# GRU over time feeding a top-2 mixture of experts, residual add

A Trainium2 kernel in Tile, and a series of changes to it. Each change is traced through the code, then its result is given.

The kernel runs 256 GRU steps as 32 blocks of eight. Each pair of steps shares one of three PSUM banks in `gates`: the scalar engine copies the biases in, the tensor engine adds the input and recurrent products, and the scalar and vector engines form the new state. For the first 28 blocks, `Route` agents pick two experts per token, `Chunk` agents scatter token rows into DRAM slots, `Slab` agents run one expert on 128 slots and `Combine` agents gather two results per token; the last four blocks use the dense `Moe` agent. Agents advance by one age per step, so their work is interleaved with the recurrence. `Pinned` calls `keep_in_program_order` on each engine's instructions, tile tracking orders shared data, and manual edges order the scatters and loads on `x_slots`.

## The reference

~~~python
import numpy as np
import jax
import jax.numpy as jnp
def _softmax(x, axis=-1):
    return jax.nn.softmax(x, axis=axis)
def _gelu(x):
    return jax.nn.gelu(x, approximate=True)
def _silu(x):
    return jax.nn.silu(x)
def _sigmoid(x):
    return jax.nn.sigmoid(x)
def _layernorm(x, axis=-1, eps=1e-05):
    m = jnp.mean(x, axis=axis, keepdims=True)
    v = jnp.var(x, axis=axis, keepdims=True)
    return (x - m) / jnp.sqrt(v + eps)
def _scatter_add(tgt, idx, src, axis=0):
    return tgt.at[idx].add(src)
def _segment_sum(src, seg, n):
    return jax.ops.segment_sum(src, seg, n)
kernel_name = 'mk_adaln_ffn_d1_seqx_r4_f74301'
def setup_inputs(seed: int=0):
    np.random.seed(seed)
    _w = jnp.asarray
    def _rec_inputs():
        import jax
        import jax.numpy as jnp
        _rk = jax.random.key(seed)
        x = -1.394e-06 + 0.9999 * jax.random.normal(jax.random.fold_in(_rk, 1), (16, 256, 512), jnp.float32)
        _lenS = 256 - jax.random.randint(jax.random.fold_in(_rk, 7), (16,), 0, max(1, 256 // 4) + 1, jnp.int32)
        _lenS2 = 256 - jax.random.randint(jax.random.fold_in(_rk, 8), (16,), 0, max(1, 256 // 4) + 1, jnp.int32)
        cond_2048 = -0.00499425 + 1.0058 * jax.random.normal(jax.random.fold_in(_rk, 11), (16, 512), jnp.float32)
        return (x, cond_2048)
    x, cond_2048 = _rec_inputs()
    def _L0_cond_setup():
        import jax, jax.numpy as jnp
        import numpy as np
        B, T, D = (16, 128, 512)
        key = jax.random.key(seed)
        k0, k1, k2, k3 = jax.random.split(key, 4)
        scale = 1.0 / np.sqrt(D)
        return {'initial_state': jax.random.normal(k0, (B, D), jnp.float32), 'inputs': jax.random.normal(k1, (B, T, D), jnp.float32), 'W_ih': jax.random.normal(k2, (D, 3 * D), jnp.float32) * scale, 'W_hh': jax.random.normal(k3, (D, 3 * D), jnp.float32) * scale, 'b_ih': jnp.zeros((3 * D,), jnp.float32), 'b_hh': jnp.zeros((3 * D,), jnp.float32)}
    _L0_cond_all = _L0_cond_setup()
    _L0_cond_in = {k: v for k, v in _L0_cond_all.items() if k in ('W_ih', 'W_hh', 'b_ih', 'b_hh')}
    del _L0_cond_all
    def _L0_ffn_setup():
        import jax, jax.numpy as jnp
        import numpy as np
        IN_F, OUT_F = (512, 512)
        N_EXPERTS, RANK, TOP_K = (8, 128, 2)
        key = jax.random.key(seed)
        k_x, k_r, k_a, k_b = jax.random.split(key, 4)
        hidden_states = jax.random.normal(k_x, (4, 1024, IN_F), dtype=jnp.float32)
        router_w = jax.random.normal(k_r, (IN_F, N_EXPERTS), dtype=jnp.float32) * IN_F ** (-0.5)
        Wa = jax.random.normal(k_a, (N_EXPERTS, IN_F, RANK), dtype=jnp.float32) * IN_F ** (-0.5)
        Wb = jax.random.normal(k_b, (N_EXPERTS, RANK, OUT_F), dtype=jnp.float32) * RANK ** (-0.5)
        return {'hidden_states': hidden_states, 'router_w': router_w, 'Wa': Wa, 'Wb': Wb}
    _L0_ffn_all = _L0_ffn_setup()
    _L0_ffn_in = {k: v for k, v in _L0_ffn_all.items() if k in ('router_w', 'Wa', 'Wb')}
    del _L0_ffn_all
    return {'x': x, 'cond_2048': cond_2048, 'L0_cond_W_ih': _L0_cond_in['W_ih'], 'L0_cond_W_hh': _L0_cond_in['W_hh'], 'L0_cond_b_ih': _L0_cond_in['b_ih'], 'L0_cond_b_hh': _L0_cond_in['b_hh'], 'L0_ffn_router_w': _L0_ffn_in['router_w'], 'L0_ffn_Wa': _L0_ffn_in['Wa'], 'L0_ffn_Wb': _L0_ffn_in['Wb']}
def reference(x, cond_2048, L0_cond_W_ih, L0_cond_W_hh, L0_cond_b_ih, L0_cond_b_hh, L0_ffn_router_w, L0_ffn_Wa, L0_ffn_Wb):
    import jax
    import jax.numpy as jnp
    def _L0_cond_ref(initial_state, inputs, W_ih, W_hh, b_ih, b_hh):
        import jax, jax.numpy as jnp
        import numpy as np
        B, T, D = (16, 128, 512)
        def cell(h, x):
            gi = x @ W_ih + b_ih
            gh = h @ W_hh + b_hh
            i_r, i_z, i_n = jnp.split(gi, 3, axis=-1)
            h_r, h_z, h_n = jnp.split(gh, 3, axis=-1)
            r = jax.nn.sigmoid(i_r + h_r)
            z = jax.nn.sigmoid(i_z + h_z)
            n = jnp.tanh(i_n + r * h_n)
            h_new = (1.0 - z) * n + z * h
            return (h_new, h_new)
        xs = jnp.swapaxes(inputs, 0, 1)
        _, hs = jax.lax.scan(cell, initial_state, xs)
        return jnp.swapaxes(hs, 0, 1)
    def _L0_ffn_ref(hidden_states, router_w, Wa, Wb):
        import jax, jax.numpy as jnp
        import numpy as np
        IN_F, OUT_F = (512, 512)
        N_EXPERTS, RANK, TOP_K = (8, 128, 2)
        B, S, D = hidden_states.shape
        x = hidden_states.reshape(-1, D)
        norm = jnp.maximum(jnp.linalg.norm(x, axis=-1, keepdims=True), 1e-12)
        router_logits = x / norm @ router_w
        routing_weights = jax.nn.softmax(router_logits.astype(jnp.float32), axis=-1)
        rw, selected_experts = jax.lax.top_k(routing_weights, TOP_K)
        rw = rw / jnp.sum(rw, axis=-1, keepdims=True)
        rw = rw.astype(hidden_states.dtype)
        combine = jnp.sum(jax.nn.one_hot(selected_experts, N_EXPERTS, dtype=rw.dtype) * rw[..., None], axis=1)
        out = jnp.zeros((x.shape[0], OUT_F), dtype=hidden_states.dtype)
        for e in range(N_EXPERTS):
            out = out + combine[:, e, None] * (x @ Wa[e] @ Wb[e])
        return out.reshape(B, S, OUT_F)
    x = x + _L0_ffn_ref(_L0_cond_ref(cond_2048, x, L0_cond_W_ih, L0_cond_W_hh, L0_cond_b_ih, L0_cond_b_hh), L0_ffn_router_w, L0_ffn_Wa, L0_ffn_Wb)
    return x
_drawn_inputs = setup_inputs
def setup_inputs(seed=0):
    import zlib
    import numpy as np
    out = dict(_drawn_inputs(seed))
    spreads = {'L0_cond_b_ih': (0.0, 0.1), 'L0_cond_b_hh': (0.0, 0.1)}
    factors = {}
    for name, (base, spread) in spreads.items():
        noise = np.random.default_rng([zlib.crc32(name.encode()), seed]).standard_normal(out[name].shape)
        drawn = base * np.exp(spread * noise) if base else spread * noise
        out[name] = jnp.asarray(drawn.astype(out[name].dtype))
    for name, factor in factors.items():
        out[name] = (out[name] * factor).astype(out[name].dtype)
    return out
~~~

## The kernel

This version passes the check below.

~~~python
from contextlib import ExitStack
import concourse.bass as bass
import concourse.tile as tile
from concourse import mybir
from concourse.masks import make_identity, make_upper_triangular
from concourse._compat import with_exitstack
FP = mybir.dt.float32
I32 = mybir.dt.int32
SYNC = mybir.DependencyInfo(
    mybir.DependencyClass.Sync, mybir.DependencyReason.DATA
)
AF = mybir.ActivationFunctionType
ALU = mybir.AluOpType
AX = mybir.AxisListType
PSUM = bass.MemoryType.PSUM
P = 128
TS = 8
NG = 3
CHUNKS = [6, 9, 7, 4, 2]
LAG = 11
class Pinned:
    def __init__(self, tc, engine):
        self.tc, self.engine = tc, engine
    def __getattr__(self, op):
        call = getattr(self.engine, op)
        def pinned(*args, **kwargs):
            return self.tc.keep_in_program_order(call(*args, **kwargs))
        return pinned
@with_exitstack
def gru_moe_kernel(
    ctx: ExitStack,
    tc: tile.TileContext,
    x: bass.AP,
    cond: bass.AP,
    w_ih: bass.AP,
    w_hh: bass.AP,
    b_ih: bass.AP,
    b_hh: bass.AP,
    router_w: bass.AP,
    wa: bass.AP,
    wb: bass.AP,
    out: bass.AP,
):
    nc = tc.nc
    pe, dve, act = (Pinned(tc, e) for e in (nc.tensor, nc.vector, nc.scalar))
    pool, sp = (Pinned(tc, e) for e in (nc.gpsimd, nc.sync))
    B, T, D = x.shape
    E, _, R = wa.shape
    NJ = D // P
    NQ = P // 32
    NB = T // TS
    NM = TS // 2
    G = 3 * D
    HE = E // 2
    const = ctx.enter_context(tc.tile_pool(name="const", bufs=1))
    xp = ctx.enter_context(tc.tile_pool(name="xp", bufs=3))
    xtp = ctx.enter_context(tc.tile_pool(name="xtp", bufs=3))
    stp = ctx.enter_context(tc.tile_pool(name="stp", bufs=3))
    rwp = ctx.enter_context(tc.tile_pool(name="rwp", bufs=2))
    chk = ctx.enter_context(tc.tile_pool(name="chk", bufs=2))
    slb = ctx.enter_context(tc.tile_pool(name="slb", bufs=3))
    dram = ctx.enter_context(
        tc.tile_pool(name="dram", bufs=2, space=bass.MemoryType.DRAM)
    )
    dramc = ctx.enter_context(
        tc.tile_pool(name="dramc", bufs=1, space=bass.MemoryType.DRAM)
    )
    moe = ctx.enter_context(tc.tile_pool(name="moe", bufs=2))
    ps_g = ctx.enter_context(tc.tile_pool(name="ps_g", bufs=1, space=PSUM))
    ps_b = ctx.enter_context(tc.tile_pool(name="ps_b", bufs=4, space=PSUM))
    ps_r = ctx.enter_context(tc.tile_pool(name="ps_r", bufs=1, space=PSUM))
    def big(name):
        return ps_b.tile([P, 512], FP, tag="big", name=name)
    xs = {}
    def load_x(i):
        xt = xp.tile([P, NM, P], FP, tag="x", name=f"x_{i}")
        for j in range(NJ):
            for s in range(2):
                p0 = 32 * j + 16 * s
                sp.dma_start(
                    xt[p0 : p0 + B],
                    x[:, i * TS + s : (i + 1) * TS : 2, j * P : (j + 1) * P],
                )
        xs[i] = xt
    load_x(0)
    h0 = const.tile([P, P], FP, name="h0")
    dve.memset(h0, 0.0)
    for j in range(NJ):
        act.dma_start(
            h0[32 * j + 16 : 32 * j + 32, :], cond[:, j * P : (j + 1) * P]
        )
    bias = const.tile([P, 4, P], FP, name="bias")
    bhh = const.tile([P, 2, P], FP, name="bhh")
    for j in range(NJ):
        q32 = slice(32 * j, 32 * j + 32)
        bi = b_ih.rearrange("(g j d) -> j g d", g=3, j=NJ)[j]
        bh = b_hh.rearrange("(g j d) -> j g d", g=3, j=NJ)[j]
        act.dma_start(bias[q32, 1:4, :], bi[None].broadcast_to([32, 3, P]))
        act.dma_start(bhh[q32], bh[None, 0:2].broadcast_to([32, 2, P]))
        act.dma_start(bias[q32, 0:1, :], bh[None, 2:3].broadcast_to([32, 1, P]))
    wih = const.tile([P, NQ, G], FP, name="wih")
    for j in range(NJ):
        sp.dma_start(
            wih[32 * j : 32 * j + 32, :, :],
            w_ih[j * P : (j + 1) * P, :].rearrange("(q c) n -> c q n", c=32),
        )
    whh = const.tile([P, NQ, G], FP, name="whh")
    for j in range(NJ):
        src = w_hh[j * P : (j + 1) * P, :].rearrange("(q c) n -> c q n", c=32)
        sp.dma_start(whh[32 * j : 32 * j + 32, :, D:G], src[:, :, 0 : 2 * D])
        sp.dma_start(whh[32 * j : 32 * j + 32, :, 0:D], src[:, :, 2 * D : G])
    load_x(1)
    wr_sb = const.tile([P, NQ, E], FP, name="wr_sb")
    wa_sb = const.tile([P, NQ, E, R], FP, name="wa_sb")
    for j in range(NJ):
        sp.dma_start(
            wr_sb[32 * j : 32 * j + 32, :, :],
            router_w[j * P : (j + 1) * P, :].rearrange("(q c) e -> c q e", c=32),
        )
        for q in range(NQ):
            d0 = j * P + q * 32
            sp.dma_start(
                wa_sb[32 * j : 32 * j + 32, q, :, :],
                wa[:, d0 : d0 + 32, :].rearrange("e c r -> c e r"),
            )
    wb_sb = const.tile([P, E, D], FP, name="wb_sb")
    sp.dma_start(wb_sb, wb.rearrange("e r f -> r e f"))
    wa_rows = dramc.tile([E * P, NQ * R], FP, name="wa_rows")
    for e in range(E):
        sp.dma_start(
            wa_rows[e * P : (e + 1) * P, :].rearrange("p (q r) -> p q r", q=NQ),
            wa_sb[:, :, e, :],
        )
    wb_rows = wb.rearrange("e r f -> (e r) f")
    zero = const.tile([P, 512], FP, name="zero")
    pool.memset(zero, 0.0)
    ones = const.tile([P, 1], FP, name="ones")
    pool.memset(ones, 1.0)
    half = const.tile([P, 1], FP, name="half")
    pool.memset(half, 0.5)
    ident = const.tile([P, P], FP, name="ident")
    make_identity(nc, ident)
    upper = const.tile([P, P], FP, name="upper")
    make_upper_triangular(nc, upper, val=1.0, diag=False)
    ones_sq = const.tile([P, P], FP, name="ones_sq")
    pool.memset(ones_sq, 1.0)
    KM = max(CHUNKS)
    SM = max((2 * P * k + (P - 1) * E) // P for k in CHUNKS)
    pages = const.tile([P, KM], FP, name="pages")
    for k in range(KM):
        pool.memset(pages[:, k : k + 1], float(P * k))
    count = const.tile([P, SM], FP, name="count")
    for k in range(SM):
        pool.memset(count[:, k : k + 1], float(k))
    before = const.tile([P, E, E], FP, name="before")
    pool.memset(before, 0.0)
    for e in range(1, E):
        pool.memset(before[:, e, 0:e], 1.0)
    x_slots, x_users = [], []
    for n in range(2):
        xd = dramc.tile([SM * P, D], FP, name=f"x_slots_{n}")
        fill = sp.dma_start(
            xd.rearrange("(p k) f -> p k f", p=P),
            zero[:, None, :].broadcast_to([P, SM, D]),
        ).ins
        x_slots.append(xd)
        x_users.append([fill.name])
    pidx_i = const.tile([P, 1], I32, name="pidx_i")
    pool.iota(pidx_i, pattern=[[0, 1]], base=0, channel_multiplier=1)
    pidx = const.tile([P, 1], FP, name="pidx")
    pool.tensor_copy(pidx, pidx_i)
    hists = []
    for n in range(3):
        hist = const.tile([P, TS, NQ, 48], FP, name=f"hist_{n}")
        pool.memset(hist, 0.0)
        hists.append(hist)
    gates = []
    for n in range(NG):
        g = ps_g.tile([P, 512], FP, name=f"g_{n}")
        for j in range(NJ):
            pe.matmul(
                g[32 * j : 32 * j + 32, :], lhsT=zero[:, 0:32], rhs=zero,
                start=True, stop=True,
            )
        gates.append(g)
    xts = {}
    seeds = []
    def seed(m):
        if m < T // 2:
            ins = act.copy(gates[m % NG], bias.rearrange("p g d -> p (g d)")).ins
            if seeds:
                tc.add_manual_dep(ins, seeds[-1].name, SYNC, reason="seen")
            seeds.append(ins)
    def trans_x(m):
        if m < T // 2:
            xt = xtp.tile([P, NQ, 32], FP, tag="xT", name=f"xT_{m}")
            dve.transpose(
                xt.rearrange("p q c -> p (q c)"), xs[m // NM][:, m % NM, :]
            )
            xts[m] = xt
    def gate_in(m, q, seen=None):
        for j in range(NJ):
            ins = pe.matmul(
                gates[m % NG][32 * j : 32 * j + 32, P:512].rearrange(
                    "p (g d) -> p g d", g=3
                ),
                lhsT=xts[m][:, q, :],
                rhs=wih[:, q, :].rearrange("p (g j d) -> p g j d", g=3, j=NJ)[
                    :, :, j, :
                ],
                start=False,
                stop=(q == NQ - 1),
                skip_group_check=True,
            ).ins
            if seen is not None and j == 0:
                tc.add_manual_dep(ins, seen.name, SYNC, reason="seen")
    def softmax(i, lg, nrm):
        rn = moe.tile([P, 1], FP, tag="rn", name=f"rn_{i}")
        dve.tensor_scalar_max(rn, nrm, 1e-12)
        dve.reciprocal(rn, rn)
        ls = moe.tile([P, E], FP, tag="ls", name=f"ls_{i}")
        dve.tensor_scalar_mul(ls, lg[:, 0:E], rn)
        mx = moe.tile([P, 1], FP, tag="mx", name=f"mx_{i}")
        dve.reduce_max(mx, ls, axis=AX.X)
        dve.tensor_scalar_mul(mx, mx, -1.0)
        ex = moe.tile([P, E], FP, tag="ex", name=f"ex_{i}")
        sm = moe.tile([P, 1], FP, tag="sm", name=f"sm_{i}")
        act.activation(ex, ls, AF.Exp, bias=mx, accum_out=sm)
        return ex, sm
    def top2(i, ex, sm, mask, cb):
        pr = moe.tile([P, 14], FP, tag="pr", name=f"pr_{i}")
        pool.memset(pr[:, E:14], 2.0)
        rs = moe.tile([P, 1], FP, tag="rs", name=f"rs_{i}")
        dve.reciprocal(rs, sm)
        dve.tensor_scalar_mul(pr[:, 0:E], ex, rs)
        m8 = moe.tile([P, 8], FP, tag="m8", name=f"m8_{i}")
        dve.max(m8, pr)
        rp = moe.tile([P, 14], FP, tag="rp", name=f"rp_{i}")
        dve.match_replace(rp, m8, pr, -1.0)
        s2 = moe.tile([P, 1], FP, tag="s2", name=f"s2_{i}")
        dve.tensor_add(s2, m8[:, 6:7], m8[:, 7:8])
        dve.reciprocal(s2, s2)
        dve.tensor_scalar(mask, rp[:, 0:E], 0.0, None, ALU.is_lt)
        dve.scalar_tensor_tensor(cb, pr[:, 0:E], s2, mask, ALU.mult, ALU.mult)
    class Chunk:
        def __init__(self, c, k):
            self.c, self.k = c, k
            self.n_slabs = (2 * P * k + (P - 1) * E) // P
            self.mask = chk.tile([P, KM + 1, E], FP, tag="mask", name=f"mask_{c}")
            self.pre = chk.tile([P, KM + 1, E], FP, tag="pre", name=f"pre_{c}")
            self.cb = chk.tile([P, KM, E], FP, tag="cb", name=f"cb_{c}")
            pool.memset(self.pre[:, 0, :], 0.0)
            pool.memset(self.mask[:, k, :], 0.0)
            self.x = x_slots[c % 2]
            self.y = dramc.tile([self.n_slabs * P, D], FP, name=f"y_slots_{c}")
            self.rows = []
            self.scatters, self.loads = [], []
        def ranks(self):
            c, k = self.c, self.k
            ps = ps_r.tile([P, 512], FP, tag="rt", name=f"rank_{c}")
            n = k * E
            pe.matmul(
                ps[:, 0 : n + E], lhsT=ones_sq,
                rhs=self.pre[:, 0 : k + 1, :].rearrange("p k e -> p (k e)"),
                start=True, stop=False,
            )
            pe.matmul(
                ps[:, 0 : n + E], lhsT=upper,
                rhs=self.mask[:, 0 : k + 1, :].rearrange("p k e -> p (k e)"),
                start=False, stop=True,
            )
            self.rank = chk.tile([P, KM + 1, E], FP, tag="rank", name=f"rk_{c}")
            dve.tensor_copy(
                self.rank[:, 0 : k + 1, :].rearrange("p k e -> p (k e)"),
                ps[:, 0 : n + E],
            )
        def places(self):
            c, k, S = self.c, self.k, self.n_slabs
            full = chk.tile([P, E, KM], FP, tag="full", name=f"full_{c}")
            dve.tensor_tensor(
                full[:, :, 0:k],
                self.rank[:, k, :, None].broadcast_to([P, E, k]),
                pages[:, None, 0:k].broadcast_to([P, E, k]),
                ALU.is_gt,
            )
            t8 = chk.tile([P, E], FP, tag="t8", name=f"t8_{c}")
            dve.reduce_sum(t8, full[:, :, 0:k], axis=AX.X)
            tri = chk.tile([P, E, E], FP, tag="tri", name=f"tri_{c}")
            dve.tensor_tensor(
                tri, before, t8[:, None, :].broadcast_to([P, E, E]), ALU.mult
            )
            first = chk.tile([P, E], FP, tag="first", name=f"first_{c}")
            dve.reduce_sum(first, tri, axis=AX.X)
            slot = chk.tile([P, KM, E], FP, tag="slot", name=f"slot_{c}")
            sv = slot[:, 0:k, :]
            dve.scalar_tensor_tensor(
                sv, first[:, None, :].broadcast_to([P, k, E]), float(P),
                self.rank[:, 0:k, :], ALU.mult, ALU.add,
            )
            dve.scalar_tensor_tensor(
                sv, sv, 1.0, self.mask[:, 0:k, :], ALU.add, ALU.mult
            )
            self.hi = chk.tile([P, KM], FP, tag="hi", name=f"hi_{c}")
            dve.reduce_max(self.hi[:, 0:k], sv, axis=AX.X)
            lo = chk.tile([P, KM], FP, tag="lo", name=f"lo_{c}")
            dve.reduce_sum(lo[:, 0:k], sv, axis=AX.X)
            dve.tensor_sub(lo[:, 0:k], lo[:, 0:k], self.hi[:, 0:k])
            self.idx = []
            for v, what in ((self.hi, "ihi"), (lo, "ilo")):
                ix = chk.tile([P, KM], I32, tag=what, bufs=3, name=f"{what}_{c}")
                dve.tensor_scalar(
                    ix[:, 0:k], v[:, 0:k], -1.0, 0.0, ALU.add, ALU.max
                )
                self.idx.append(ix)
            self.t8, self.first, self.sv = t8, first, sv
        def experts(self):
            c, k, S = self.c, self.k, self.n_slabs
            end = chk.tile([P, E], FP, tag="end", name=f"end_{c}")
            dve.tensor_add(end, self.first, self.t8)
            past = chk.tile([P, SM, E - 1], FP, tag="past", name=f"past_{c}")
            dve.tensor_tensor(
                past[:, 0:S, :],
                end[:, None, 0 : E - 1].broadcast_to([P, S, E - 1]),
                count[:, 0:S, None].broadcast_to([P, S, E - 1]),
                ALU.is_le,
            )
            ef = chk.tile([P, SM], FP, tag="ef", name=f"ef_{c}")
            dve.reduce_sum(ef[:, 0:S], past[:, 0:S, :], axis=AX.X)
            self.wrow = chk.tile([P, SM], I32, tag="wrow", name=f"wrow_{c}")
            dve.tensor_scalar(
                self.wrow[:, 0:S], ef[:, 0:S], float(P), pidx, ALU.mult, ALU.add
            )
            eq = chk.tile([P, KM, E], FP, tag="eq", name=f"eq_{c}")
            dve.tensor_tensor(
                eq[:, 0:k, :], self.sv,
                self.hi[:, 0:k, None].broadcast_to([P, k, E]), ALU.is_equal,
            )
            dve.tensor_mul(eq[:, 0:k, :], eq[:, 0:k, :], self.cb[:, 0:k, :])
            whi = chk.tile([P, KM], FP, tag="whi", bufs=3, name=f"whi_{c}")
            dve.reduce_sum(whi[:, 0:k], eq[:, 0:k, :], axis=AX.X)
            wlo = chk.tile([P, KM], FP, tag="wlo", bufs=3, name=f"wlo_{c}")
            dve.reduce_sum(wlo[:, 0:k], self.cb[:, 0:k, :], axis=AX.X)
            dve.tensor_sub(wlo[:, 0:k], wlo[:, 0:k], whi[:, 0:k])
            self.w = [whi, wlo]
        def fetch(self, k):
            ht = moe.tile([P, D], FP, tag="ht2", bufs=2, name=f"ht2_{self.c}_{k}")
            sp.dma_start(ht, self.rows[k].rearrange("b t d -> (b t) d"))
            self.ht = getattr(self, "ht", {})
            self.ht[k] = ht
        def scatter(self, k):
            for ix in self.idx:
                ins = pool.indirect_dma_start(
                    out=self.x[:, :],
                    out_offset=bass.IndirectOffsetOnAxis(ap=ix[:, k : k + 1], axis=0),
                    in_=self.ht[k][:, :],
                    in_offset=None,
                    bounds_check=SM * P - 1,
                    oob_is_err=False,
                ).ins
                key = f"scatter_{self.c}"
                if self.scatters:
                    tc.declare_no_dep(ins, group=key, reason="different slots")
                tc.add_to_no_dep_group(key, ins)
                for name in x_users[self.c % 2]:
                    tc.add_manual_dep(ins, name, SYNC, reason="slots")
                self.scatters.append(ins.name)
        def tables(self):
            k = self.k
            PE = [[] for _ in range(6)] + [[("ranks",)]]
            AFTER = [[] for _ in range(7)]
            AFTER[6] = [("places",), ("fetch", 0), ("fetch", 1)]
            AFTER.append([("experts",)] + [("scatter", 0), ("scatter", 1)])
            for n in range(2, k, 2):
                AFTER[-1] += [("fetch", m) for m in (n, n + 1) if m < k]
                AFTER.append([("scatter", m) for m in (n, n + 1) if m < k])
            PE += [[] for _ in range(len(AFTER) - len(PE))]
            self.PE, self.AFTER = PE, AFTER
    class Route:
        def __init__(self, i, hist, rows, chunk, k):
            self.i, self.hist, self.rows = i, hist, rows
            self.chunk, self.k = chunk, k
        def keep(self):
            hd = dram.tile([B, TS, D], FP, tag="H", bufs=14, name=f"H_{self.i}")
            for j in range(NJ):
                for s in range(2):
                    p0 = 32 * j + 16 * s
                    sp.dma_start(
                        hd[:, s:TS:2, j * P : (j + 1) * P],
                        self.rows[p0 : p0 + B, s:TS:2, :],
                    )
            self.chunk.rows.append(hd)
        def fetch(self):
            self.ht = moe.tile([P, D], FP, tag="ht", name=f"ht_{self.i}")
            sp.dma_start(
                self.ht, self.chunk.rows[self.k].rearrange("b t d -> (b t) d")
            )
        def logits(self):
            rt = ps_r.tile([P, 512], FP, tag="rt", name=f"rt_{self.i}")
            for q in range(NQ):
                pe.matmul(
                    rt[:, 0:E],
                    lhsT=self.hc[:, q, :], rhs=wr_sb[:, q, :],
                    start=(q == 0), stop=(q == NQ - 1),
                )
            self.rt = rt
        def gather(self):
            self.hc = moe.tile([P, NQ, P], FP, tag="hc", name=f"hc_{self.i}")
            for q in range(NQ):
                pool.tensor_copy(
                    self.hc[:, q, :].rearrange("p (b t) -> p b t", t=TS),
                    self.hist[:, :, q, 16:32].rearrange("p t b -> p b t"),
                )
        def soft0(self):
            self.lg = moe.tile([P, E], FP, tag="lgs", name=f"lg_{self.i}")
            dve.tensor_copy(self.lg, self.rt[:, 0:E])
        def norm(self):
            i = self.i
            ss = moe.tile([P, 1], FP, tag="ss", name=f"ss_{i}")
            act.activation(self.ht, self.ht, AF.Square, accum_out=ss)
            self.nrm = moe.tile([P, 1], FP, tag="nrm", name=f"nrm_{i}")
            pool.tensor_tensor(self.nrm, ss, half, ALU.pow)
        def soft1(self):
            self.ex, self.sm = softmax(self.i, self.lg, self.nrm)
        def soft2(self):
            ch, k = self.chunk, self.k
            top2(self.i, self.ex, self.sm, ch.mask[:, k, :], ch.cb[:, k, :])
            pool.tensor_add(ch.pre[:, k + 1, :], ch.pre[:, k, :], ch.mask[:, k, :])
        PE = [[], [("logits",)], [], [], [], []]
        AFTER = [
            [("keep",), ("gather",)],
            [("fetch",), ("soft0",)],
            [],
            [("norm",)],
            [("soft1",)],
            [("soft2",)],
        ]
    class Slab:
        def __init__(self, chunk, n):
            self.chunk, self.n = chunk, n
            self.name = f"{chunk.c}_{n}"
        def load(self):
            n, ch = self.n, self.chunk
            self.xg = slb.tile([P, P // 32, P], FP, tag="xg", name=f"xg_{self.name}")
            for j in range(NJ):
                ins = sp.dma_start(
                    self.xg[32 * j : 32 * j + 32],
                    ch.x[n * P : (n + 1) * P, j * P : (j + 1) * P].rearrange(
                        "(g s) d -> s g d", s=32
                    ),
                ).ins
                for name in ch.scatters:
                    tc.add_manual_dep(ins, name, SYNC, reason="slots")
                ch.loads.append(ins.name)
            if n == ch.n_slabs - 1:
                x_users[ch.c % 2] = ch.loads
        def weights(self):
            n, ch = self.n, self.chunk
            self.wa = slb.tile([P, NQ, R], FP, tag="wag", name=f"wag_{self.name}")
            self.wb = slb.tile([P, D], FP, tag="wbg", name=f"wbg_{self.name}")
            for dst, src in (
                (self.wa.rearrange("p q r -> p (q r)"), wa_rows[:, :]),
                (self.wb[:, :], wb_rows),
            ):
                pool.indirect_dma_start(
                    out=dst,
                    out_offset=None,
                    in_=src,
                    in_offset=bass.IndirectOffsetOnAxis(
                        ap=ch.wrow[:, n : n + 1], axis=0
                    ),
                    bounds_check=E * P - 1,
                    oob_is_err=False,
                )
        def turn(self):
            self.xt = slb.tile([P, NQ, P], FP, tag="xgT", bufs=2, name=f"xgT_{self.name}")
            dve.transpose(
                self.xt.rearrange("p q (g s) -> p g q s", s=32),
                self.xg.rearrange("p g (q c) -> p g q c", c=32),
            )
        def down(self):
            ps = big(f"at_ps_{self.name}")
            for q in range(NQ):
                for c in range(NJ):
                    c32 = slice(32 * c, 32 * c + 32)
                    pe.matmul(
                        ps[c32, 0:P], lhsT=self.wa[:, q, c32], rhs=self.xt[:, q, :],
                        start=(q == 0), stop=(q == NQ - 1),
                    )
            self.ps = ps
        def mid(self):
            self.at = slb.tile([P, P], FP, tag="at", bufs=2, name=f"at_{self.name}")
            act.copy(self.at, self.ps[:, 0:P])
        def up(self):
            ps = big(f"y_ps_{self.name}")
            for c in range(NJ):
                c32 = slice(32 * c, 32 * c + 32)
                pe.matmul(
                    ps[c32, :], lhsT=self.at[:, c32], rhs=self.wb,
                    start=True, stop=True,
                )
            self.ps = ps
        def store(self):
            n = self.n
            y = slb.tile([P, D], FP, tag="y", bufs=2, name=f"y_{self.name}")
            act.copy(y, self.ps)
            sp.dma_start(self.chunk.y[n * P : (n + 1) * P, :], y)
        PE = [[], [], [], [], [("down",)], [("up",)]]
        AFTER = [[("load",)], [], [("weights",)], [("turn",)], [("mid",)], [("store",)]]
    class Combine:
        def __init__(self, i, chunk, k):
            self.i, self.chunk, self.k = i, chunk, k
        def load(self):
            i, ch = self.i, self.chunk
            self.xr = moe.tile([P, D], FP, tag="xr", name=f"xr_{i}")
            sp.dma_start(self.xr, x[:, i * TS : (i + 1) * TS, :])
            self.y = []
            for n, ix in enumerate(ch.idx):
                y = slb.tile([P, D], FP, tag=f"yg{n}", bufs=2, name=f"yg_{i}_{n}")
                pool.indirect_dma_start(
                    out=y[:, :],
                    out_offset=None,
                    in_=ch.y[:, :],
                    in_offset=bass.IndirectOffsetOnAxis(
                        ap=ix[:, self.k : self.k + 1], axis=0
                    ),
                    bounds_check=ch.n_slabs * P - 1,
                    oob_is_err=False,
                )
                self.y.append(y)
        def add(self, n):
            i, k = self.i, self.k
            if n == 0:
                self.o = moe.tile([P, D], FP, tag="o", name=f"o_{i}")
            dve.scalar_tensor_tensor(
                self.o, self.y[n], self.chunk.w[n][:, k : k + 1],
                self.o if n else self.xr, ALU.mult, ALU.add,
            )
            if n:
                sp.dma_start(out[:, i * TS : (i + 1) * TS, :], self.o)
        PE = [[], [], [], [], []]
        AFTER = [[("load",)], [], [], [("add", 0)], [("add", 1)]]
    class Moe:
        def __init__(self, i, hist):
            self.i, self.hist = i, hist
            self.ps = {}
        def prep(self):
            i = self.i
            hc = moe.tile([P, NQ, P], FP, tag="hc", name=f"hc_{i}")
            for q in range(NQ):
                pool.tensor_copy(
                    hc[:, q, :].rearrange("p (b t) -> p b t", t=TS),
                    self.hist[:, :, q, 16:32].rearrange("p t b -> p b t"),
                )
            sq = moe.tile([P, NQ, P], FP, tag="sq", bufs=1, name=f"sq_{i}")
            pool.tensor_mul(sq, hc, hc)
            self.hc, self.sq = hc, sq
            self.xr = moe.tile([P, D], FP, tag="xr", name=f"xr_{i}")
            sp.dma_start(self.xr, x[:, i * TS : (i + 1) * TS, :])
        def route(self):
            i = self.i
            rt = ps_r.tile([P, 512], FP, tag="rt", name=f"rt_{i}")
            for q in range(NQ):
                pe.matmul(
                    rt[:, 0:E], lhsT=self.hc[:, q, :], rhs=wr_sb[:, q, :],
                    start=(q == 0), stop=(q == NQ - 1),
                )
            for q in range(NQ):
                pe.matmul(
                    rt[:, E : E + 1], lhsT=self.sq[:, q, :], rhs=ones,
                    start=(q == 0), stop=(q == NQ - 1),
                )
            self.rt = rt
        def soft1(self):
            i = self.i
            lg = moe.tile([P, E + 1], FP, tag="lg", name=f"lg_{i}")
            dve.tensor_copy(lg, self.rt[:, 0 : E + 1])
            nrm = moe.tile([P, 1], FP, tag="nrm", name=f"nrm_{i}")
            pool.tensor_tensor(nrm, lg[:, E : E + 1], half, ALU.pow)
            self.lg, self.nrm = lg, nrm
        def soft2(self):
            self.ex, self.sm = softmax(self.i, self.lg, self.nrm)
        def soft3(self):
            i = self.i
            mask = moe.tile([P, E], FP, tag="mask", name=f"mask_b{i}")
            self.cb = moe.tile([P, E], FP, tag="cb", name=f"cb_b{i}")
            top2(i, self.ex, self.sm, mask, self.cb)
            self.a = moe.tile([P, E, R], FP, tag="a", bufs=1, name=f"a_{i}")
            self.aT = moe.tile([P, E, P], FP, tag="aT", bufs=1, name=f"aT_{i}")
        def down(self, s, q):
            if q == 0:
                self.ps["a", s] = big(f"a_ps_{self.i}_{s}")
            for c in range(NJ):
                c32 = slice(32 * c, 32 * c + 32)
                pe.matmul(
                    self.ps["a", s][c32, :],
                    lhsT=self.hc[:, q, c32],
                    rhs=wa_sb[:, q, s * HE : (s + 1) * HE, :].rearrange(
                        "p e r -> p (e r)"
                    ),
                    start=(q == 0),
                    stop=(q == NQ - 1),
                )
        def scale(self, s):
            e4 = slice(s * HE, (s + 1) * HE)
            dve.tensor_mul(
                self.a[:, e4, :],
                self.ps.pop(("a", s)).rearrange("p (e r) -> p e r", e=HE),
                self.cb[:, e4, None].broadcast_to([P, HE, R]),
            )
        def trans(self, s):
            ps = big(f"aT_ps_{self.i}_{s}")
            for k in range(HE):
                pe.transpose(
                    ps[:, k * P : (k + 1) * P], self.a[:, s * HE + k, :], ident
                )
            self.ps["t", s] = ps
        def evict(self, s):
            act.copy(
                self.aT[:, s * HE : (s + 1) * HE, :].rearrange("p e t -> p (e t)"),
                self.ps.pop(("t", s)),
            )
        def up(self, e):
            if e == 0:
                self.ps["o"] = big(f"o_ps_{self.i}")
            for c in range(NJ):
                c32 = slice(32 * c, 32 * c + 32)
                pe.matmul(
                    self.ps["o"][c32, :],
                    lhsT=self.aT[:, e, c32],
                    rhs=wb_sb[:, e, :],
                    start=(e == 0),
                    stop=(e == E - 1),
                )
        def store(self):
            i = self.i
            o = moe.tile([P, D], FP, tag="o", name=f"o_{i}")
            dve.tensor_add(o, self.ps.pop("o"), self.xr)
            sp.dma_start(out[:, i * TS : (i + 1) * TS, :], o)
        PE = [
            [],
            [("route",)],
            [("down", 0, 0), ("down", 0, 1)],
            [("down", 0, 2), ("down", 0, 3)],
            [("down", 1, 0), ("down", 1, 1)],
            [("down", 1, 2), ("down", 1, 3), ("trans", 0)],
            [("trans", 1), ("up", 0), ("up", 1)],
            [("up", 2), ("up", 3)],
            [("up", 4), ("up", 5)],
            [("up", 6), ("up", 7)],
        ]
        AFTER = [
            [("prep",)],
            [("soft1",)],
            [("soft2",)],
            [("soft3",)],
            [("scale", 0)],
            [("evict", 0), ("scale", 1)],
            [("evict", 1)],
            [],
            [],
            [("store",)],
        ]
    def h_in(hist, t):
        return hist[:, t, :, 0:32] if t % 2 == 0 else hist[:, t, :, 16:48]
    def step(i, t, hT, hrow, rows):
        g = gates[(i * NM + t // 2) % NG]
        for q in range(NQ):
            for j in range(NJ):
                pe.matmul(
                    g[32 * j : 32 * j + 32, 0 : 3 * P].rearrange(
                        "p (g d) -> p g d", g=3
                    ),
                    lhsT=hT[:, q, :],
                    rhs=whh[:, q, :].rearrange("p (g j d) -> p g j d", g=3, j=NJ)[
                        :, :, j, :
                    ],
                    start=False,
                    stop=(q == NQ - 1),
                    skip_group_check=True,
                )
        rz = stp.tile([P, 2 * P], FP, tag="rz", bufs=4, name=f"rz_{i}_{t}")
        seen = act.activation(rz, g[:, P : 3 * P], AF.Tanh, scale=0.5).ins
        n = stp.tile([P, P], FP, tag="n", name=f"n_{i}_{t}")
        dve.scalar_tensor_tensor(
            n, rz[:, 0:P], 1.0, g[:, 0:P], ALU.add, ALU.mult
        )
        dve.scalar_tensor_tensor(
            n, n, 0.5, g[:, 3 * P : 4 * P], ALU.mult, ALU.add
        )
        act.activation(n, n, AF.Tanh)
        zh = stp.tile([P, P], FP, tag="zh", name=f"zh_{i}_{t}")
        dve.scalar_tensor_tensor(
            zh, rz[:, P : 2 * P], 1.0, hrow, ALU.add, ALU.mult
        )
        zc = stp.tile([P, P], FP, tag="zc", name=f"zc_{i}_{t}")
        dve.tensor_scalar(zc, rz[:, P : 2 * P], -0.5, 0.5, ALU.mult, ALU.add)
        dve.tensor_mul(n, n, zc)
        hn = rows[:, t, :]
        dve.scalar_tensor_tensor(hn, zh, 0.5, n, ALU.mult, ALU.add)
        hist = hists[i % 3]
        lo = 16 if t % 2 == 0 else 0
        dve.transpose(
            hist[:, t, :, lo : lo + 32], hn.rearrange("p (q c) -> p q c", q=NQ)
        )
        return h_in(hist, t), seen
    def back(hT, name):
        hrow = stp.tile([P, P], FP, tag="h", name=name)
        dve.transpose(hrow.rearrange("p (q c) -> p q c", q=NQ), hT)
        return hrow
    h0T = const.tile([P, NQ, 48], FP, name="h0T")
    pool.memset(h0T, 0.0)
    dve.transpose(h0T[:, :, 0:32], h0.rearrange("p (q c) -> p q c", q=NQ))
    hT = h0T[:, :, 16:48]
    hrow = back(hT, "h_first")
    trans_x(0)
    trans_x(1)
    dve.tensor_add(bias[:, 1:3, :], bias[:, 1:3, :], bhh)
    seed(0)
    seed(1)
    for q in range(NQ):
        gate_in(0, q)
    agents = []
    starts = {}
    end = 0
    ends = []
    for k in CHUNKS:
        end += k * TS
        ends.append(end)
    ready = [e + LAG for e in ends]
    until = ready[1:] + [ready[-1] + TS * CHUNKS[-1]]
    slabs = [(2 * P * k + (P - 1) * E) // P for k in CHUNKS]
    def at_step(n, make):
        starts.setdefault(n, []).append(make)
    chunks = []
    for c, k in enumerate(CHUNKS):
        at_step(ends[c] - k * TS, lambda c=c, k=k: chunks.append(Chunk(c, k)))
        for n in range(slabs[c]):
            at_step(
                ready[c] + n * (until[c] - ready[c]) // slabs[c],
                lambda c=c, n=n: agents.append(Slab(chunks[c], n)),
            )
        for n in range(k):
            at_step(
                until[c] + len(Slab.PE) + 2 * n,
                lambda c=c, k=k, n=n: agents.append(
                    Combine(ends[c] // TS - k + n, chunks[c], n)
                ),
            )
    def advance(phase):
        for g in agents:
            if phase == 0:
                g.age = getattr(g, "age", -1) + 1
            for what, *args in (g.PE, g.AFTER)[phase][g.age]:
                getattr(g, what)(*args)
        if phase == 1:
            agents[:] = [g for g in agents if g.age + 1 < len(g.PE)]
    def new_rows(i):
        rows = rwp.tile([P, TS, P], FP, tag="rows", name=f"rows_{i}")
        dve.memset(rows[0:1, 0, 0:1], 0.0)
        return rows
    n_sparse = sum(CHUNKS)
    now = 0
    rows_next = new_rows(0)
    for i in range(NB):
        if i + 2 < NB:
            load_x(i + 2)
        rows, rows_next = rows_next, None
        for t in range(TS):
            for make in starts.pop(now, []):
                make()
            now += 1
            m = i * NM + t // 2
            hT, seen = step(i, t, hT, hrow, rows)
            if m + 1 < T // 2:
                q = 0 if t % 2 == 0 else 2
                gate_in(m + 1, q)
                gate_in(m + 1, q + 1, seen)
            advance(0)
            hrow = back(hT, f"h_{i}_{t}")
            advance(1)
            if t % 2 == 0:
                trans_x(m + 2)
            else:
                seed(m + 2)
            if t == TS - 2:
                rows_next = new_rows(i + 1)
        if i < n_sparse:
            ch = chunks[-1]
            k = i - (ends[ch.c] // TS - ch.k)
            agents.append(Route(i, hists[i % 3], rows, ch, k))
            if k == ch.k - 1:
                ch.tables()
                agents.append(ch)
        else:
            agents.append(Moe(i, hists[i % 3]))
    while agents or starts:
        for make in starts.pop(now, []):
            make()
        now += 1
        advance(0)
        advance(1)
_INS = [
    "x",
    "cond_2048",
    "L0_cond_W_ih",
    "L0_cond_W_hh",
    "L0_cond_b_ih",
    "L0_cond_b_hh",
    "L0_ffn_router_w",
    "L0_ffn_Wa",
    "L0_ffn_Wb",
]
_OUTS = [((16, 256, 512), "float32")]
def kernel(**inputs):
    import numpy as _np
    import concourse.bacc as _bacc
    import concourse.tile as _tile
    from concourse import mybir as _mybir
    from concourse.bass_utils import run_bass_kernel_spmd as _run
    nc = _bacc.Bacc("TRN2", target_bir_lowering=False, num_devices=1)
    arrays, args = {}, []
    for name in _INS:
        a = _np.ascontiguousarray(inputs[name])
        arrays[f"in_{name}_dram"] = a
        args.append(
            nc.dram_tensor(
                f"in_{name}_dram", a.shape, _mybir.dt.from_np(a.dtype), kind="ExternalInput"
            ).ap()
        )
    for i, (shape, dtype) in enumerate(_OUTS):
        dt = _mybir.dt.from_np(_np.dtype(dtype))
        args.append(nc.dram_tensor(f"out_{i}_dram", shape, dt, kind="ExternalOutput").ap())
    with _tile.TileContext(nc) as tc:
        gru_moe_kernel(tc, *args)
    r = _run(nc, [arrays], core_ids=[0])
    got = tuple(r.results[0][f"out_{i}_dram"] for i in range(len(_OUTS)))
    return got[0]
~~~

## The check

Each version is built for the chip and then run in the instruction-level simulator with its race detector on. The run must end, and the outputs must be finite and agree with the reference within bounds. A version can fail by a data race (a PSUM bank conflict among them), a semaphore race, a deadlock, NaN or inf, wrong values, a read of memory that it has not written, or a refusal by the build. The simulator fills memory that was never written with NaN and refuses most reads of bytes that still belong to an earlier tile. Tile gives a tile its slot at its first write; tiles of one tag take their slots in the order in which the code first writes them, while other ready work may be reordered; a deadlock over slots is found when the kernel is built.

## Change 1, to the kernel above

~~~diff
--- before.py
+++ after.py
@@ -184,13 +184,9 @@
             )
         gates.append(g)
     xts = {}
-    seeds = []
     def seed(m):
         if m < T // 2:
-            ins = act.copy(gates[m % NG], bias.rearrange("p g d -> p (g d)")).ins
-            if seeds:
-                tc.add_manual_dep(ins, seeds[-1].name, SYNC, reason="seen")
-            seeds.append(ins)
+            act.copy(gates[m % NG], bias.rearrange("p g d -> p (g d)"))
     def trans_x(m):
         if m < T // 2:
             xt = xtp.tile([P, NQ, 32], FP, tag="xT", name=f"xT_{m}")
@@ -198,9 +194,9 @@
                 xt.rearrange("p q c -> p (q c)"), xs[m // NM][:, m % NM, :]
             )
             xts[m] = xt
-    def gate_in(m, q, seen=None):
+    def gate_in(m, q):
         for j in range(NJ):
-            ins = pe.matmul(
+            pe.matmul(
                 gates[m % NG][32 * j : 32 * j + 32, P:512].rearrange(
                     "p (g d) -> p g d", g=3
                 ),
@@ -211,9 +207,7 @@
                 start=False,
                 stop=(q == NQ - 1),
                 skip_group_check=True,
-            ).ins
-            if seen is not None and j == 0:
-                tc.add_manual_dep(ins, seen.name, SYNC, reason="seen")
+            )
     def softmax(i, lg, nrm):
         rn = moe.tile([P, 1], FP, tag="rn", name=f"rn_{i}")
         dve.tensor_scalar_max(rn, nrm, 1e-12)
@@ -415,8 +409,9 @@
             dve.tensor_copy(self.lg, self.rt[:, 0:E])
         def norm(self):
             i = self.i
+            junk = moe.tile([P, D], FP, tag="junk", bufs=1, name=f"junk_{i}")
             ss = moe.tile([P, 1], FP, tag="ss", name=f"ss_{i}")
-            act.activation(self.ht, self.ht, AF.Square, accum_out=ss)
+            act.activation(junk, self.ht, AF.Square, accum_out=ss)
             self.nrm = moe.tile([P, 1], FP, tag="nrm", name=f"nrm_{i}")
             pool.tensor_tensor(self.nrm, ss, half, ALU.pow)
         def soft1(self):
@@ -678,8 +673,8 @@
                     stop=(q == NQ - 1),
                     skip_group_check=True,
                 )
-        rz = stp.tile([P, 2 * P], FP, tag="rz", bufs=4, name=f"rz_{i}_{t}")
-        seen = act.activation(rz, g[:, P : 3 * P], AF.Tanh, scale=0.5).ins
+        rz = stp.tile([P, 2 * P], FP, tag="rz", name=f"rz_{i}_{t}")
+        act.activation(rz, g[:, P : 3 * P], AF.Tanh, scale=0.5)
         n = stp.tile([P, P], FP, tag="n", name=f"n_{i}_{t}")
         dve.scalar_tensor_tensor(
             n, rz[:, 0:P], 1.0, g[:, 0:P], ALU.add, ALU.mult
@@ -702,7 +697,7 @@
         dve.transpose(
             hist[:, t, :, lo : lo + 32], hn.rearrange("p (q c) -> p q c", q=NQ)
         )
-        return h_in(hist, t), seen
+        return h_in(hist, t)
     def back(hT, name):
         hrow = stp.tile([P, P], FP, tag="h", name=name)
         dve.transpose(hrow.rearrange("p (q c) -> p q c", q=NQ), hT)
@@ -770,11 +765,10 @@
                 make()
             now += 1
             m = i * NM + t // 2
-            hT, seen = step(i, t, hT, hrow, rows)
+            hT = step(i, t, hT, hrow, rows)
             if m + 1 < T // 2:
-                q = 0 if t % 2 == 0 else 2
-                gate_in(m + 1, q)
-                gate_in(m + 1, q + 1, seen)
+                for q in (0, 1) if t % 2 == 0 else (2, 3):
+                    gate_in(m + 1, q)
             advance(0)
             hrow = back(hT, f"h_{i}_{t}")
             advance(1)
~~~

The change removes the manual edges through `seeds` and `seen`, gives `rz` the three slots of `stp` instead of four, and has `norm` write its squares to a one-slot `junk` tile. Two things are to be checked: whether the remaining tracked dependencies order every `seed`, `gate_in` and `step` access to `gates`, and whether `junk` and the three `rz` slots fit SBUF and are freed in time.

`seed(m)` writes all 512 columns of `gates[m % NG]`; `gate_in` adds to columns 128 to 511 and `step` to columns 0 to 383 of the same tile. Each call names that tile, so copy before matmul, matmul before reader and reader before the next copy are all tracked. `seed(m + 2)` reuses the bank last read by pair m - 1. The `seen` edge joined a matmul on bank (m + 1) % 3 to a reader of bank m % 3, and `seeds` joined copies on different banks that pinned `act` already orders. Neither guarded shared data.

The pools take 108,992 (`const`), 6,144, 1,536, 9,216 (`stp`), 8,192, 7,872, 35,840 and 33,984 (`moe` with `junk`) bytes per partition, 211,776 together. The Trainium skill, in "SBUF — State Buffer", leaves about 208 KiB. The three vector readers of `rz` all feed `hn`, which the next step's matmuls need, so they finish before the next `rz` is written. `junk` is touched only by the `Square` on pinned `act`, once per eight steps.

Verdict: it passes the check.

Result: the version passed the check.

## Change 2, to the kernel above

~~~diff
--- before.py
+++ after.py
@@ -42,8 +42,7 @@
     out: bass.AP,
 ):
     nc = tc.nc
-    pe, dve, act = (Pinned(tc, e) for e in (nc.tensor, nc.vector, nc.scalar))
-    pool, sp = (Pinned(tc, e) for e in (nc.gpsimd, nc.sync))
+    pe, dve, act, pool, sp = nc.tensor, nc.vector, nc.scalar, nc.gpsimd, nc.sync
     B, T, D = x.shape
     E, _, R = wa.shape
     NJ = D // P
@@ -53,7 +52,7 @@
     G = 3 * D
     HE = E // 2
     const = ctx.enter_context(tc.tile_pool(name="const", bufs=1))
-    xp = ctx.enter_context(tc.tile_pool(name="xp", bufs=3))
+    xp = ctx.enter_context(tc.tile_pool(name="xp", bufs=2))
     xtp = ctx.enter_context(tc.tile_pool(name="xtp", bufs=3))
     stp = ctx.enter_context(tc.tile_pool(name="stp", bufs=3))
     rwp = ctx.enter_context(tc.tile_pool(name="rwp", bufs=2))
@@ -67,7 +66,7 @@
     )
     moe = ctx.enter_context(tc.tile_pool(name="moe", bufs=2))
     ps_g = ctx.enter_context(tc.tile_pool(name="ps_g", bufs=1, space=PSUM))
-    ps_b = ctx.enter_context(tc.tile_pool(name="ps_b", bufs=4, space=PSUM))
+    ps_b = ctx.enter_context(tc.tile_pool(name="ps_b", bufs=3, space=PSUM))
     ps_r = ctx.enter_context(tc.tile_pool(name="ps_r", bufs=1, space=PSUM))
     def big(name):
         return ps_b.tile([P, 512], FP, tag="big", name=name)
~~~

The change replaces the `Pinned` wrappers with the plain engines, so program order is no longer kept, and cuts `xp` to two buffers and `ps_b` to three. Two things are to be checked: whether slot waits on tags such as `x` and `big` close no cycle under the scheduler's order, and whether tracked and manual dependencies alone order all work on `gates` and `x_slots`.

Tag `x` has two slots, so `load_x(i + 2)`, coded at step 8i, waits for the last reader of block i's tile, `trans_x(4i + 3)`, coded in step 8i + 2. That transpose needs only the loaded tile and an `xT` slot read out by `gate_in(4i)`, coded before block i. Block i + 2's tile is first read in step 8i + 12. In code order `big` peaks at four, first in step 236: two `a_ps` tiles of `Moe`, one slab's `y_ps`, then the next slab's `at_ps`. The fourth waits for `scale(0)` or `store`, neither of which needs it. Each `big` tile is drained by one consumer that depends only on `big` tiles earlier in code order, so no circle forms, and a waiting write does not hold back other ready work.

All accesses to `gates` go through tracked tiles, with `seeds` and `seen` still present. Each scatter waits for every name in `x_users`, the fill or the loads of chunk c - 2, and each slab load waits for every name in `ch.scatters`. The no-dependency group frees only scatters into distinct slots.

Verdict: it passes the check.

Result: the version passed the check.

## Change 3, on top of change 1

~~~diff
--- before.py
+++ after.py
@@ -736,7 +736,7 @@
             )
         for n in range(k):
             at_step(
-                until[c] + len(Slab.PE) + 2 * n,
+                until[c] + len(Slab.PE) + n,
                 lambda c=c, k=k, n=n: agents.append(
                     Combine(ends[c] // TS - k + n, chunks[c], n)
                 ),
~~~

The change starts the `Combine` agents of a chunk one step apart instead of two. Two things are to be checked: whether each `load` can get its `xr`, `yg0` and `yg1` slots, two per tag, from `add` calls that the pinned engine orders let run first, and whether every `Slab.store` into `ch.y` still precedes the gathers that read it.

For chunk 0, `until[0]` is 131 and `len(Slab.PE)` is 6, so the agents load at steps 137, 138, 139 and so on, while `add` comes at ages 3 and 4. The first agent's two adds stand at steps 140 and 141. At step 139 the third agent loads. Its `xr` and `yg0` slots come free with the first agent's `add(0)` at step 140. Its `yg1` gather finds both slots held by agents one and two, and the first is released only by the first agent's `add(1)` at step 141.

The fourth agent's `yg1` gather, coded at step 140, cannot take a slot before that one, and pinned `pool` keeps what is coded next behind it. Block 16's `Route`, listed ahead of the first `Combine`, runs `soft2` at step 141: its `pool.memset(pr[:, E:14], 2.0)` is behind the gather, and `dve.max(m8, pr)` needs it. Pinned `dve` cannot pass that `max` to reach `add(1)`. So the gather waits for `add(1)`, `add(1)` for `max`, `max` for the memset, and the memset for the gather: deadlock.

The other place holds: slab stores for the chunk are coded before step 137, and reads of `ch.y` are tracked.

Verdict: it deadlocks.

Result: the version deadlocked.

~~~text
DeadlockException: Deadlock detected!
Tile yg_2_1_8231 (needed by I-8234, InstDMACopy from kernel.py::27) is waiting for a slot of tag 'yg1' of pool 'slb' (bufs=2); all of that tag's slots are held by yg_0_1_8083, yg_1_1_8148.
Tile yg_3_0_8305 (needed by I-8308, InstDMACopy from kernel.py::27) is waiting for a slot of tag 'yg0' of pool 'slb' (bufs=2); all of that tag's slots are held by yg_1_0_8144, yg_2_0_8227.
Tile wag_1_7_8889 (needed by I-8893, InstDMACopy from kernel.py::27) is waiting for a slot of tag 'wag' of pool 'slb' (bufs=3); all of that tag's slots are held by wag_1_4_8392, wag_1_5_8606, wag_1_6_8750.
Tile xr_3_8303 (needed by I-8304, InstDMACopy from kernel.py::27) is waiting for a slot of tag 'xr' of pool 'moe' (bufs=2); all of that tag's slots are held by xr_1_8142, xr_2_8225.
[cut]
~~~

## Change 4, on top of change 1

~~~diff
--- before.py
+++ after.py
@@ -184,9 +184,13 @@
             )
         gates.append(g)
     xts = {}
+    seeds = []
     def seed(m):
         if m < T // 2:
-            act.copy(gates[m % NG], bias.rearrange("p g d -> p (g d)"))
+            ins = act.copy(gates[m % NG], bias.rearrange("p g d -> p (g d)")).ins
+            if seeds:
+                tc.add_manual_dep(ins, seeds[-1].name, SYNC, reason="seen")
+            seeds.append(ins)
     def trans_x(m):
         if m < T // 2:
             xt = xtp.tile([P, NQ, 32], FP, tag="xT", name=f"xT_{m}")
~~~

The change records each `act.copy` of `seed` in `seeds` and adds a manual `SYNC` edge to it from the previous one. Two things are to be checked: whether each added edge points to a copy that the pinned scalar engine issues earlier, so that no wait closes a cycle, and whether `gate_in` and `step` still add onto `gates` only after the matching `seed`.

`seed` runs for m = 0 and 1 before the loop and then as `seed(m + 2)` after each odd step, up to `seed(127)`. `seeds[-1]` is always the copy appended by the preceding call, so the 127 edges run from each copy back to the one issued before it on pinned `act`. The earlier copy waits for accesses to its own bank, `gates[(m - 1) % NG]`, for `bias` and for the copy before it, all coded before it. Nothing it needs lies behind the later copy, so every wait ends.

The matching copy is coded at the end of pair m - 2, `gate_in(m, q)` in pair m - 1 and `step` in pair m. The copy covers all 512 columns, and both kinds of matmul write inside them, so write-after-write tracking holds the matmuls back. They use `start=False`; the initial zero matmuls with `start=True` set the written bits. The Trainium skill, in "PSUM — Partial Sum Buffer", states that scalar engine writes neither set nor clear those bits. The matmuls therefore add onto the copied bias.

Verdict: it passes the check.

Result: the version passed the check.
